# A change to a kernel

A Trainium2 kernel in raw Bass. Each change is traced through the code before it is run; then its result is given, and at the end why.

## The inputs

From the reference program:

~~~python
kernel_name = 'mk_adaln_attn_ffn_d1_seqx_r8_65ba74'
~~~

The reference program's inputs, by name, type and shape:

~~~text
x: float32 [4, 256, 256]
fside_BxSxS_0: float32 [4, 256, 256]
cond_512: float32 [4, 64]
L0_cond_w: float32 [256]
L0_cond_u: float32 [256]
L0_attn_Wq: float32 [256, 2048]
L0_attn_Wk: float32 [256, 512]
L0_attn_Wv: float32 [256, 512]
L0_attn_Wg: float32 [2048, 4]
L0_attn_Wd: float32 [512, 4]
L0_attn_Wo: float32 [2048, 256]
L0_cond2_w: float32 [256]
L0_cond2_u: float32 [256]
L0_ffn_gate_weight: float32 [64, 256]
L0_ffn_gate_up_weights: float32 [64, 256, 192]
L0_ffn_down_weights: float32 [64, 96, 256]
~~~

## The kernel

This version passes the check below. Parts that the changes do not touch are left out, as marked.

~~~python
from contextlib import ExitStack
import numpy as np
import concourse.bass as bass
from concourse import mybir
ALU = mybir.AluOpType
ACT = mybir.ActivationFunctionType
AX = mybir.AxisListType
F32 = mybir.dt.float32
F32R = mybir.dt.float32r
U32 = mybir.dt.uint32
I32 = mybir.dt.int32
SP_ENGINE = mybir.EngineType.SP
# ... lines 13 to 15 left out
P = 128
KIB = 1024
# ... lines 18 to 24 left out
def adaln_attn_ffn(nc, x_t, side_t, cond, wu_t, wq_l, wk_l, wv_l, wq_t, wv_t, wgd_l, wo_l, gw_t, experts, out):
    _, NB, CC, T = side_t.shape
    C = CC * P
    NT = NB * T
    NTB = NT // P
    TB = T // P
    HD = P
    H = wq_l.shape[2] // HD
    KV = wk_l.shape[2] // HD
    G = H // KV
    NE = gw_t.shape[2]
    EW = experts.shape[2]
    I2 = (EW - C) // CC
    I = I2 // 2
    TD = cond.shape[1]
    TOPK = 8
    SCALE = float(HD) ** -0.5
    NU = NB * KV
    RW = C + 4
    CAP = NT
    HALF = NT // 2
    R = P // 2
    MORE = P
    NMORE = CAP // R - 1
    NROW = 10
# ... lines 50 to 56 stand in the diff
    bias_d = nc.dram_tensor("bias_rows", [NB, KV, T], F32, kind="Internal").ap()
    empty_d = nc.dram_tensor("empty_rows", [NB, KV, T], F32, kind="Internal").ap()
    slot_d = nc.dram_tensor("slot_rows", [NE * CAP, RW], F32, kind="Internal").ap()
    pair_d = nc.dram_tensor("pair_rows", [NPAIR, C], F32, kind="Internal").ap()
    with ExitStack() as ctx:
        slab_base = [0]
        slab = ctx.enter_context(nc.sbuf_tensor("slab", [P, SLAB // 4], F32))
        base = nc.sbuf_base - SLAB
        def at(name, shape, off, dt=F32):
            return nc.alloc_sbuf_tensor_at(name, shape, dt, offset=base + off)
        def sem(name):
            return ctx.enter_context(nc.semaphore(name))
        ps = ctx.enter_context(nc.psum_tensor("ps", [P, 8, BANK], F32))
        o = 0
        def take(n):
            nonlocal o
            r = o
            o += n
            return r
# ... lines 76 to 101 left out
        gs = tiny("gs", [P, TB, KV])
# ... lines 103 to 136 left out
        wo_sb = at("wo_sb", [P, H, C], take(16 * KIB))
# ... lines 138 to 143 left out
        r3 = take(16 * KIB)
        row_off = take(3 * KIB)
        rows_off = [take(TOPK * RW * 4), r2 + 12 * KIB]
        spare = take(5 * KIB)
        assert o <= SLAB, o / KIB
        wT = at("wT", [P, H, C], r2)
        wvT = at("wvT", [P, KV, C], r2 + 16 * KIB)
# ... lines 151 to 164 left out
        lg0 = [at(f"lg0_{i}", [P, G, P], r3 + 6 * KIB * i) for i in range(2)]
        lg1 = [at(f"lg1_{i}", [P, G, T], r3 + 6 * KIB * i + 2 * KIB) for i in range(2)]
        oT = at("oT", [P, G, T], r3 + 12 * KIB)
        gmix = at("gmix", [KV, 2, C], row_off)
        brow = at("brow", [8, P], row_off + KIB + 512)
        bscan = at("bscan", [8, P], row_off + 2 * KIB)
        erow = at("erow", [8, P], row_off + 2 * KIB + 512)
        zero = at("zero", [P, RW], rows_off[0])
        rows = [at(f"rows{i}", [P, TOPK, RW], off) for i, off in enumerate(rows_off + [r3])]
# ... lines 174 to 176 left out
        rl, rrep, picked, rcomb, key = (at(n, [P, TB, NE], h0 + 2 * KIB + 512 * i)
                                        for i, n in enumerate(("rl", "rrep", "picked", "rcomb", "key")))
# ... lines 179 to 181 left out
        before = at("before", [P, 3, NE], row_off)
        e_base = at("e_base", [P, NE], row_off + 768)
        pair_slot = at("pair_slot", [P, NTB, TOPK], row_off + 1024, U32)
        rtop = at("rtop", [P, TB, TOPK], row_off + 1280)
        rmx = at("rmx", [P, TB], row_off + 1344)
        rs8 = at("rs8", [P, TB], row_off + 1376)
        ri8 = at("ri8", [P, TB], row_off + 1408)
        cond_b = at("cond_b", [P, NB * TD], k0)
        t_left, t_num, t_has = (at(n, [P, NE, NMORE], off) for n, off in (
            ("t_left", r1 + 12 * KIB), ("t_num", r1), ("t_has", h0)))
# ... lines 192 to 200 stand in the diff
        to_dump = at("to_dump", [P, (NE + MORE) // 2], take(384))
        dest = at("dest", [P, (NE + MORE) // 2], take(384), U32)
        assert o <= 24 * KIB
        o = spare
        t_off = at("t_off", [P, 2, MORE // 2], take(512), I32)
        t_rows = at("t_rows", [P, MORE], take(512), I32)
        aact = [at(f"aact{i}", [P, 2, I], off) for i, off in enumerate((aact0, take(2 * I * 4)))]
        row_size = (RW * 4 + 31) // 32 * 32
        xrow = [at(f"xrow{i}", [P, RW], take(row_size) if i < 3 else (i - 3) * row_size) for i in range(NROW)]
        assert (NROW - 3) * row_size <= 8 * KIB
# ... lines 211 to 217 stand in the diff
        ld_wgd, ld_wvt, ld_wtq = sem("ld_wgd"), sem("ld_wvt"), [sem(f"ld_wtq{i}") for i in range(4)]
        ld_cond, ld_wu, ld_gw, ld_wk, ld_wv, ld_wq, ld_wo = (
            sem(n) for n in ("ld_cond", "ld_wu", "ld_gw", "ld_wk", "ld_wv", "ld_wq", "ld_wo"))
        ident_ready = sem("ident_ready")
        gate_mix = sem("gate_mix")
        gmix_out, gmix_turned = sem("gmix_out"), sem("gmix_turned")
        gate_mix_out = sem("gate_mix_out")
        sig_ready = sem("sig_ready")
# ... lines 226 to 259 left out
        cols_read = sem("cols_read")
# ... lines 261 to 264 left out
        xt_done, xt_copied, gu_done, silu_done, act_ready, at_done, at_copied, dn_done, out_copied, dest_ready = (
            sem(n) for n in ("xt_done", "xt_copied", "gu_done", "silu_done", "act_ready", "at_done", "at_copied", "dn_done",
                             "out_copied", "dest_ready"))
        scattered = [sem(f"scattered{i}") for i in range(NOUT)]
# ... lines 269 to 282 left out
        job_no = {j: i for i, j in enumerate(jobs)}
# ... lines 284 to 289 left out
        def routed(u, step):
            return [b for b, r in enumerate(routed_from) if r + step == u]
# ... lines 292 to 297 left out
        def sent_in(u):
            return [t for t, r in enumerate(block_round) if r == u]
# ... lines 300 to 308 left out
        NDBL = len(SEQ)
        pair_ld = [[wts_ld[2 * r + h] for h in range(2)] for r in range(TOPK)]
        wts_landing = 16 * (PER // 2)
        pair_landing = wts_landing + 16
        GROUPS = [[d] for d in range(TOPK // 2)] + [[d, d + 1] for d in range(TOPK // 2, NDBL, 2)]
        NG = len(GROUPS)
        group_of = {d: g for g, ds in enumerate(GROUPS) for d in ds}
        FIRST_EXTRA = SEQ.index(FIXED)
# ... lines 317 to 322 stand in the diff
        late_two = free_scored + 7
        def two_kept(i):
            return wts[:, 2 * i * EW:2 * (i + 1) * EW].rearrange("p (e n) -> p e n", e=2)
# ... lines 326 to 332 stand in the diff
        def _(sp):
            by_batch = lambda a, b: a[:, :, b * T:(b + 1) * T]
            sp.dma_start(by_batch(vT, 0), side_t[:, 0]).then_inc(ld_side[0], 16)
            sp.dma_start(wu[:], wu_t).then_inc(ld_wu, 16)
            sp.dma_start(cond_b[:], cond.rearrange("(o b) d -> o (b d)", o=1).to_broadcast([P, NB * TD])).then_inc(ld_cond, 16)
            sp.dma_start(wgd_sb[:], wgd_l).then_inc(ld_wgd, 16)
            for i in range(KV):
                sp.dma_start(wT[:, i * G:(i + 1) * G], wq_t[:, i * G:(i + 1) * G]).then_inc(ld_wtq[i], 16)
# ... lines 341 to 350 left out
            for b in range(NB):
# ... lines 352 to 367 left out
                if b == 0:
                    sp.wait_ge(zeroed, 1)
                    first_rows = slot_d.rearrange("(e r) c -> r e c", e=NE)[0:R]
                    sp.dma_start(first_rows, zero[0:R].unsqueeze(1).to_broadcast([R, NE, RW])).then_inc(zeroed, 16)
            def load_two(i):
                sp.dma_start(two_kept(i), two_experts(i)).then_inc(wts_ld[2 * i // PER], 16)
            def load_rows(d, first):
                if d >= NROW:
                    sp.wait_ge(dest_ready, group_of[d - NROW] + 1)
                for h in range(2):
                    sp.dma_start(xrow[d % NROW][h * R:(h + 1) * R], slot_d[first[h], :]).then_inc(rows_ld[d % NROW], 16)
# ... lines 379 to 391 left out
            for d in range(NDBL):
# ... lines 393 to 398 left out
                if j < FIXED:
                    load_rows(d, [slice((2 * j + h) * CAP, (2 * j + h) * CAP + R) for h in range(2)])
                else:
# ... lines 402 to 404 left out
                    if m % AHEAD == 0:
                        _, r16 = nc.values_load_multi_w_load_instructions(
                            t_rows[0:1, 2 * m:2 * (m + AHEAD)], engines=[SP_ENGINE], min_val=0, max_val=NE * CAP - R,
# ... lines 408 to 410 left out
                    load_rows(d, [bass.ds(r, R) for r in base_of[m]])
            sp.wait_ge(dn_done, group_of[LAST_EXTRA] + 1)
            for r in range(TOPK):
                last = NDBL - TOPK // 2 + r // 2
                if r % 2 == 0:
                    for i in range(NOUT) if r == 0 else [last % NOUT]:
                        sp.wait_ge(scattered[i], 16 * len(range(i, last + 1, NOUT)))
# ... lines 418 to 430 left out
        def _(pool):
# ... lines 432 to 439 left out
            def cond_products(job):
# ... lines 441 to 443 left out
                nc.gpsimd.tensor_tensor(eukv[:], euk[:], vT[:, :, b * T:(b + 1) * T], ALU.mult).then_inc(cond_uv, 1)
# ... lines 445 to 455 left out
            def number_rows(t):
# ... lines 457 to 459 left out
                nc.gpsimd.iota(r[:, :, C + 1], pattern=[[NT, TOPK]], base=t, channel_multiplier=NTB,
# ... lines 461 to 463 left out
            def number_last_rows(t):
                r = rows[row_buf(t)]
                if t == LAST[1]:
                    pool.wait_ge(pt_done, 3 * NU)
                    nc.gpsimd.memset(r[:, :, C:RW], 0.0).then_inc(pad_set, 1)
# ... lines 469 to 471 left out
                nc.gpsimd.iota(r[:, :, C + 1], pattern=[[NT, TOPK]], base=t, channel_multiplier=NTB,
# ... lines 473 to 497 left out
            for u in range(NU):
# ... lines 499 to 511 left out
                if u == KV:
# ... lines 513 to 519 left out
                    nc.gpsimd.iota(i_off[:], pattern=[[R, NMORE]], base=R, channel_multiplier=0, allow_small_or_imprecise_dtypes=True)
                    nc.gpsimd.iota(ei_row[:], pattern=[[CAP, NE], [R, NMORE]], base=0, channel_multiplier=0,
# ... lines 522 to 527 left out
                    for r in rows[:2]:
                        nc.gpsimd.memset(r[:, :, C:RW], 0.0).then_inc(pad_set, 1)
# ... lines 530 to 538 left out
            number_last_rows(LAST[0])
            pool.wait_ge(ids_set, NTB)
            for j in range(TOPK):
                k = TOPK - 1 - j
                for i, t in enumerate(LAST):
                    pool.wait_ge(rows_x, t + 1)
                    pool.wait_ge(rows_w, TOPK * LAST[0] + 2 * j + i + 1)
                    nc.gpsimd.indirect_dma_start(
# ... lines 547 to 552 stand in the diff
                nc.gpsimd.indirect_dma_start(
                    out=pair_d, out_offset=bass.IndirectOffsetOnAxis(ap=dest[:, d:d + 1], axis=0),
                    in_=out_rows(d), in_offset=None, bounds_check=NPAIR - 1, oob_is_err=False).then_inc(scattered[d % NOUT], 16)
        @block.scalar
        def _(act):
            seq = [0]
            def link(ins):
                seq[0] += 1
                ins.then_inc(act_seq, 1)
                act.wait_ge(act_seq, seq[0])
            copy = lambda o_, i_, s=1.0: nc.scalar.activation(o_, i_, ACT.Copy, scale=s)
            def proj_hi_part(j):
# ... lines 565 to 568 left out
                if kind == "Q":
                    p3 = p.rearrange("p (m t) -> p m t", m=2)
                    copy(qh[:, 2 * h:2 * h + 2, :], p3[:, :, P:T], -SCALE)
                    copy(qf[:, 2 * h:2 * h + 2, :], p3[:, :, 0:P], -SCALE).then_inc(proj_hi, 1)
                elif kind == "K":
# ... lines 574 to 576 left out
                    copy(kf[:, 2 * h:2 * h + 2, :], p3[:, :, 0:P])
                    copy(kh[:, 2 * h:2 * h + 2, :], p3).then_inc(proj_hi, 1)
                elif kind == "V":
                    if h == 0:
                        copy(vf[i % 2][:, h, 0:BANK // 2], p[:, 0:BANK // 2]).then_inc(proj_hi, 1)
                    else:
                        copy(vf[i % 2][:, h, :], p)
                        copy(vh1[i % 2][:], p).then_inc(proj_hi, 1)
                elif kind == "G":
                    copy(gd[:], p[:, 0:TB * 2 * KV].rearrange("p (t e) -> p t e", t=TB)).then_inc(proj_hi, 1)
                    act.wait_ge(proj_lo, k + 1)
                    nc.scalar.activation(gs[:], ge[:], ACT.Exp).then_inc(gate_exp, 1)
                else:
                    if i > 0:
                        act.wait_ge(rows_stored, 32 * i)
                    copy(brow[:], p[0:8, 0:P]).then_inc(proj_hi, 1)
# ... lines 593 to 596 left out
            def h_hi_part(b):
                act.wait_ge(h_full, b + 1)
                copy(hh[:, b % 2], hf[:, b % 2]).then_inc(h_hi, 1)
            def normalise(u):
                act.wait_ge(recips, u + 1)
                for lg, c in ((lg0, 0), (lg1, G)):
                    for h in range(G):
                        t = lg[u % 2][:, h, :]
                        ins = copy(t, t, rinv[:, u % 2, c + h:c + h + 1])
# ... lines 606 to 633 left out
            def fill_rows(t):
# ... lines 635 to 640 left out
                copy(rows[row_buf(t)][:, :, 0:C], ps[:, turn_bank(t), 0:C].unsqueeze(1).to_broadcast([P, TOPK, C])).then_inc(rows_x, 1)
# ... lines 642 to 652 left out
            def wq_high(n):
                act.wait_ge(ld_wq, 16)
                w = slice(n * G * HD, (n + 1) * G * HD)
                copy(wqh[:, :, w], wq_raw[:, :, w]).then_inc(wq_hi, 1)
            act.wait_ge(gate_mix, 1)
            copy(gmix[:], ps[0:KV, 7, :].rearrange("p (s c) -> p s c", s=2)).then_inc(gmix_out, 1)
            act.wait_ge(gmix_turned, 1)
            copy(wgd[:].rearrange("p c (s n) -> p s c n", s=2),
# ... lines 661 to 663 left out
            for i, j in enumerate(first_projs[:4]):
# ... lines 665 to 676 left out
            for u in range(NU):
                n = u % KV
                early, late = round_parts(u)
                for i in range(3):
                    act.wait_ge(pt_done, 3 * u + i + 1)
                    copy(pt[i][:], ps[:, turned_bank[i], :]).then_inc(pt_copied, 1)
# ... lines 683 to 702 left out
                for i in range(2):
                    act.wait_ge(ot_done, 2 * u + i + 1)
                    copy(oT[:, :, i * P:(i + 1) * P], ps[:, 5 + i, :].rearrange("p (g q) -> p g q", g=G)).then_inc(ot_copied, 1)
# ... lines 706 to 724 left out
                        h_hi_part(jb)
            load_table(ACT.Sigmoid, 0)
            for i in range(TB):
                sig_block(i)
            load_table(ACT.Exp, 1)
            route_exp(NB - 1)
            for t in LAST:
                fill_rows(t)
            load_table(ACT.Silu, 2)
            def copy_turned(a):
                n = len(GROUPS[a])
# ... lines 736 to 748 stand in the diff
                act.wait_ge(dn_done, a + 1)
                act.wait_ge(dest_ready, a + 1)
                for x in GROUPS[a]:
                    if x >= NOUT:
                        act.wait_ge(scattered[x % NOUT], 16 * (x // NOUT))
# ... lines 754 to 760 stand in the diff
                    act.wait_ge(rows_ready, 1)
                nc.scalar.dma_start(two_kept(i), two_experts(i)).then_inc(wts_ld[2 * i // PER], 16)
            dn_off = {}
            def copy_down(g):
                for d in GROUPS[g]:
                    m = SEQ[d] - FIXED
                    if m < 0:
                        continue
                    if m == 0:
                        act.wait_ge(rows_ready, 1)
                        for i in range(LOADS):
                            act.wait_ge(wts_ld[i], wts_landing)
                        for i in range(3):
                            act.wait_ge(scattered[i], 16)
                    if m % AHEAD == 0:
                        _, o8 = nc.values_load_multi_w_load_instructions(
                            t_off[0:1, 1, m:m + AHEAD], engines=[ACT_ENGINE], min_val=0, max_val=(NE - 1) * EW,
                            skip_runtime_bounds_check_because="each is 0 or an expert's number times the width of its weights")
                        for k in range(AHEAD):
                            dn_off[m + k] = o8[k]
                    if m >= NCOPY:
                        act.wait_ge(dn_done, group_of[FIRST_EXTRA + m - NCOPY] + 1)
                    copy(copy_dn[m % NCOPY][0:I], wts[0:I, bass.ds(dn_off[m] + CC * I2, C)]).then_inc(dn_copied, 1)
            for k in range(NTB // 2):
# ... lines 785 to 801 stand in the diff
                        load_two(i)
                    next_two += 3
                elif g > 2:
                    for i in range(next_two, min(next_two + len(outs), FIXED)):
                        load_two(i)
                        next_two += 1
            for i in range(2):
                act.wait_ge(pe_folded, i + 1)
                copy(pairs[0][:, HB + 2 * i:HB + 2 * i + 2], ps[:, i, :].rearrange("p (b c) -> p b c", b=2)).then_inc(y_copied, 1)
        @block.vector
        def _(dve):
# ... lines 813 to 819 left out
            def cond_part(c, b, part):
# ... lines 821 to 830 left out
                elif part == 1:
                    dve.wait_ge(cond_exp, n + 1)
                    link(V.tensor_tensor(ekv[:], ek[:], v, ALU.mult))
                    for cc in range(CC):
                        dd = d(cc).to_broadcast([P, T])
                        V.tensor_tensor_scan(out=nf[:, cc, :], data0=dd, data1=ekv[:, cc, :], initial=0.0, op0=ALU.mult, op1=ALU.add)
                        ins = V.tensor_tensor_scan(out=df[:, cc, :], data0=dd, data1=ek[:, cc, :], initial=0.0, op0=ALU.mult, op1=ALU.add)
# ... lines 838 to 846 left out
                else:
                    dve.wait_ge(cond_sum, 2 * (n + 1))
                    if c == 0:
                        link(V.scalar_tensor_tensor(out=nf[:], in0=nf[:], scalar=ofac[:, b:b + 1], in1=df[:], op0=ALU.mult, op1=ALU.mult))
                        dve.wait_ge(sig_ready, b + 1)
                        V.tensor_tensor(hf[:, b % 2], nf[:], sig[:, :, b * T:(b + 1) * T], ALU.mult).then_inc(h_full, 1)
                    else:
                        link(V.scalar_tensor_tensor(out=sig[:, :, b * T:(b + 1) * T], in0=nf[:], scalar=ofac[:, b:b + 1], in1=df[:], op0=ALU.mult, op1=ALU.mult))
            def rev(a):
                return a[:, ::-1]
            def scan_back(c, b, cc):
                dd = decay[:, c, cc, b:b + 1].to_broadcast([P, T])
                V.tensor_tensor_scan(out=rev(nb_[:, cc, 0:T]), data0=dd, data1=rev(ekv[:, cc, :]), initial=0.0, op0=ALU.mult, op1=ALU.add)
                return V.tensor_tensor_scan(out=rev(db_[:, cc, 0:T]), data0=dd, data1=rev(ek[:, cc, :]), initial=0.0, op0=ALU.mult, op1=ALU.add)
            def join_scans(c, b, scanned):
                link(scanned)
                for cc in range(CC):
                    dd = decay[:, c, cc, b:b + 1]
                    V.scalar_tensor_tensor(out=nf[:, cc, :], in0=nb_[:, cc, 1:T + 1], scalar=dd, in1=nf[:, cc, :], op0=ALU.mult, op1=ALU.add)
                    ins = V.scalar_tensor_tensor(out=df[:, cc, :], in0=db_[:, cc, 1:T + 1], scalar=dd, in1=df[:, cc, :], op0=ALU.mult, op1=ALU.add)
# ... lines 867 to 870 left out
            def proj_lo_part(j):
# ... lines 872 to 875 left out
                if kind == "Q":
                    s_ = slice(2 * h, 2 * h + 2)
                    V.scalar_tensor_tensor(out=ql[:, s_, :], in0=p.rearrange("p (m t) -> p m t", m=2)[:, :, P:T], scalar=-SCALE,
                                           in1=f32(qh[:, s_, :]), op0=ALU.mult, op1=ALU.subtract).then_inc(proj_lo, 1)
# ... lines 880 to 888 left out
                elif kind == "G":
                    V.tensor_scalar(ge[:], gd[:, :, 0:KV], -1.0, SIG_CAP, ALU.mult, ALU.min).then_inc(proj_lo, 1)
                    dve.wait_ge(gate_exp, i + 1)
                    link(V.tensor_scalar(gs[:], gs[:], 1.0, None, ALU.add))
                    link(V.reciprocal(gs[:], gs[:]))
                    link(V.scalar_tensor_tensor(out=gs[:], in0=gs[:], scalar=FLT_MIN, in1=gs[:], op0=ALU.is_ge, op1=ALU.mult))
                    link(V.tensor_tensor(gb[:], gs[:], gd[:, :, KV:2 * KV], ALU.mult))
                    link(V.scalar_tensor_tensor(out=gs[:], in0=gb[:], scalar=FLT_MIN, in1=gb[:], op0=ALU.is_ge, op1=ALU.mult))
                    link(V.tensor_scalar(gb[:], gs[:], FLT_MIN, -BIG, ALU.is_ge, ALU.mult))
                    V.scalar_tensor_tensor(out=bneg[:].rearrange("p n t -> p t n"), in0=gb[:], scalar=BIG, in1=gs[:],
                                           op0=ALU.add, op1=ALU.subtract).then_inc(bias_ready, 1)
                else:
# ... lines 901 to 905 left out
                    V.tensor_scalar(erow[:], bscan[:], BIG / 2, 1.0 / T, ALU.is_ge, ALU.mult).then_inc(empty_ready, 1)
# ... lines 907 to 919 left out
            def row_sums(u):
                dve.wait_ge(exps, 3 * u + 3)
                link(V.scalar_tensor_tensor(out=rsum[:, u % 2, 0:G], in0=mneg[:, u % 2, 0:G], scalar=float(T - P) / BIG,
                                            in1=rsum[:, u % 2, 0:G], op0=ALU.mult, op1=ALU.add))
# ... lines 924 to 926 left out
            def route_h(b):
                dve.wait_ge(sig2_ready, b + 1)
                s_ = slice(b * T, (b + 1) * T)
                V.tensor_tensor(vT[:, :, s_], vT[:, :, s_], sig[:, :, s_], ALU.mult).then_inc(h2_full, 1)
# ... lines 931 to 934 left out
            def route_pick(b):
# ... lines 936 to 948 left out
                link(V.tensor_tensor(rrep[:], rl[:], picked[:], ALU.mult))
                link(V.tensor_reduce(rs8[:], rrep[:], AX.X, ALU.add))
                link(V.reciprocal(ri8[:], rs8[:]))
                link(V.tensor_tensor(rcomb[:], rrep[:], wide(ri8[:]), ALU.mult))
            def route_key(b):
# ... lines 954 to 957 left out
                link(V.tensor_tensor(key[:], key[:], picked[:], ALU.mult))
# ... lines 959 to 964 left out
            def route_rows(n):
# ... lines 966 to 971 left out
                for k in range(TOPK):
                    V.scalar_tensor_tensor(out=hit[:, k, :], in0=key[:, t, :], scalar=ktop[:, n, k:k + 1], in1=rcomb[:, t, :],
                                           op0=ALU.is_equal, op1=ALU.mult, accum_out=rows[n % 2][:, k, C:C + 1]).then_inc(rows_w, 1)
# ... lines 975 to 982 left out
            link(V.tensor_scalar(dfac[:], tf[:], 0.5, 0.5, ALU.mult, ALU.add))
            V.tensor_scalar(ofac[:], tf[:], 0.2, 0.8, ALU.mult, ALU.add)
            for c in range(2):
                for cc in range(CC):
                    ins = V.tensor_scalar(decay[:, c, cc, :], dfac[:], edec[:, c, cc:cc + 1], None, ALU.mult)
# ... lines 988 to 991 left out
            for acc, scanned in ((df, db_), (nf, nb_)):
                for cc in range(CC):
                    ins = V.scalar_tensor_tensor(out=acc[:, cc, :], in0=scanned[:, cc, 1:T + 1], scalar=decay[:, 0, cc, 0:1],
                                                 in1=acc[:, cc, :], op0=ALU.mult, op1=ALU.add)
# ... lines 996 to 1019 left out
            for u in range(NU):
# ... lines 1021 to 1060 left out
                if u == NU - 1:
                    dve.wait_ge(out_done, NB)
                    xs = xT[:, :, b * T:(b + 1) * T]
                    link(V.tensor_tensor(xs, ps[:, 7, :].rearrange("p (m t) -> p m t", m=CC), xs, ALU.add))
                elif n == KV - 1:
                    dve.wait_ge(out_done, b + 1)
                    xs = xT[:, :, b * T:(b + 1) * T]
                    V.tensor_tensor(xs, ps[:, 7, :].rearrange("p (m t) -> p m t", m=CC), xs, ALU.add).then_inc(x_added, 1)
# ... lines 1069 to 1085 left out
            def add_block(i):
                dve.wait_ge(out_done, NB + i + 1)
                xs = xT[:, :, last_cols(i)]
                V.tensor_tensor(xs, ps[:, i, 0:CC * P].rearrange("p (m t) -> p m t", m=CC), xs, ALU.add).then_inc(x_added, 1)
            def h2_block(i):
                dve.wait_ge(sig2_ready, NB + i)
                s_ = last_cols(i)
                V.tensor_tensor(vT[:, :, s_], vT[:, :, s_], sig[:, :, s_], ALU.mult).then_inc(h2_full, 1)
# ... lines 1094 to 1097 left out
            def slots_block(i):
# ... lines 1099 to 1102 left out
                link(V.tensor_tensor(key[:, i, :], key[:, i, :], picked[:, i, :], ALU.mult))
                link(V.max(ktop[:, LAST[i], :], key[:, i, :]))
                link(V.tensor_scalar(pair_slot[:, LAST[i], :], ktop[:, LAST[i], :], -1.0, None, ALU.add))
            def last_hit(m):
# ... lines 1107 to 1110 left out
                V.scalar_tensor_tensor(out=hit[:, m % TOPK, :], in0=key[:, i, :], scalar=ktop[:, n, k:k + 1], in1=rcomb[:, i, :],
                                       op0=ALU.is_equal, op1=ALU.mult, accum_out=rows[row_buf(n)][:, k, C:C + 1]).then_inc(rows_w, 1)
# ... lines 1113 to 1128 left out
            link(V.tensor_scalar(upper[:], iota_p[:], float(R), float(R), ALU.is_ge, ALU.mult))
            link(V.tensor_tensor(row_in[:], iota_p[:], upper[:], ALU.subtract))
            link(V.tensor_scalar(row_back[:], row_in[:], -1.0, float(R - 1), ALU.mult, ALU.add))
# ... lines 1132 to 1134 left out
            part = lambda h: slice(h * R, (h + 1) * R)
# ... lines 1136 to 1138 left out
            link(V.tensor_scalar(to_dump[:, 0:FIXED], valid[:, 0:FIXED], 1.0, dump_p[:, 0:1], ALU.is_lt, ALU.mult))
            V.tensor_tensor(t_left[:], cnt.unsqueeze(2).to_broadcast([P, NE, NMORE]),
                            i_off[:].unsqueeze(1).to_broadcast([P, NE, NMORE]), ALU.subtract).then_inc(cols_read, 1)
            dve.wait_ge(cols_read, 1)
            def tile_table(step):
                if step == 0:
                    V.tensor_scalar(t_num[:], t_left[:], float(R), None, ALU.min)
                    link(V.tensor_scalar(t_has[:], t_left[:], 0.0, None, ALU.is_gt))
                elif step == 1:
                    V.tensor_tensor_scan(out=flat(t_left[:]), data0=ones[:, 0:1].to_broadcast([P, NE * NMORE]), data1=flat(t_has[:]),
                                         initial=0.0, op0=ALU.mult, op1=ALU.add)
                    link(V.tensor_tensor(ei_row[:], t_num[:], ei_row[:], ALU.add))
                    link(V.tensor_tensor(t_left[:], t_left[:], t_has[:], ALU.mult))
                elif step < 5:
                    of = (ei_row, t_num, ei_off)[step - 2]
                    link(V.scalar_tensor_tensor(out=flat(t_has[:]), in0=flat(t_left[:]), scalar=tile_no[:, 0:1], in1=flat(of[:]),
                                                op0=ALU.is_equal, op1=ALU.mult, accum_out=t_cols[:, step - 2:step - 1]))
                    if step == 4:
                        V.tensor_copy(t_has[:, 0, 0:1], t_cols[:, 0:1]).then_inc(cols_ready, 1)
                else:
# ... lines 1159 to 1165 left out
                    V.tensor_scalar(to_dump[:, FIXED:FIXED + EXTRA], valid[:, FIXED:FIXED + EXTRA], 1.0, dump_p[:, 0:1], ALU.is_lt,
                                    ALU.mult).then_inc(cols_read, 1)
            def copy_turned_rows(g):
                n = len(GROUPS[g])
                dve.wait_ge(xt_done, g + 1)
                if g >= len(xg):
                    dve.wait_ge(gu_done, g - len(xg) + 1)
                V.tensor_copy(xg[g % len(xg)][:, 0:n].rearrange("p k a t -> p (k a t)"), ps[:, g % 2, 0:n * C]).then_inc(xt_copied, 1)
            def find_rows(g):
                if GROUPS[g][0] == FIRST_EXTRA:
                    dve.wait_ge(cols_read, 2)
                for d in GROUPS[g]:
                    j = SEQ[d]
                    V.tensor_copy(wcol[:, d:d + 1], xrow[d % NROW][:, C:C + 1])
                    ins = V.scalar_tensor_tensor(out=dest[:, d:d + 1], in0=xrow[d % NROW][:, C + 1:C + 2], scalar=valid[:, j:j + 1],
                                                 in1=to_dump[:, j:j + 1], op0=ALU.mult, op1=ALU.add)
                ins.then_inc(dest_ready, 1)
            def weigh(u):
                dve.wait_ge(silu_done, u + 1)
# ... lines 1185 to 1192 stand in the diff
                for d in GROUPS[g]:
                    m = SEQ[d] - FIXED
                    if m < 0:
                        continue
                    if m == 0:
                        dve.wait_ge(rows_ready, 1)
                        for i in range(LOADS):
                            dve.wait_ge(wts_ld[i], wts_landing)
                    if m % AHEAD == 0:
                        _, o8 = nc.values_load_multi_w_load_instructions(
                            t_off[0:1, 1, m:m + AHEAD], engines=[DVE_ENGINE], min_val=0, max_val=(NE - 1) * EW,
                            skip_runtime_bounds_check_because="each is 0 or an expert's number times the width of its weights")
                        for k in range(AHEAD):
                            gu_off[m + k] = o8[k]
                    if m >= NCOPY:
                        dve.wait_ge(gu_done, group_of[FIRST_EXTRA + m - NCOPY] + 1)
# ... lines 1209 to 1224 stand in the diff
                    tile_table(0)
                    tile_table(1)
                elif g == 1:
                    tile_table(2)
                    tile_table(3)
                elif g == 2:
                    tile_table(4)
            for r in range(TOPK):
# ... lines 1233 to 1238 left out
        def _(pe):
# ... lines 1240 to 1243 left out
            T_ = lambda o_, i_, n=P: nc.tensor.transpose(o_, i_, ident[0:n, 0:n])
            pe.wait_ge(ld_wgd, 16)
            for m in range(H):
                if m % G == 0:
                    pe.wait_ge(ld_wtq[m // G], 16)
                nc.tensor.matmul(ps[0:KV, 7, 0:C], wgd_sb[:, m, :], wT[:, m, :], start=(m == 0), stop=(m == H - 1))
            pe.wait_ge(ld_wvt, 16)
            for m in range(KV):
                ins = nc.tensor.matmul(ps[0:KV, 7, C:2 * C], wgd_sb[:, H + m, :], wvT[:, m, :], start=(m == 0), stop=(m == KV - 1))
# ... lines 1253 to 1255 left out
            for j in range(2 * CC):
                ins = T_(ps[:, 6, j * KV:(j + 1) * KV], gmix[:, j // CC, j % CC * P:(j % CC + 1) * P], KV)
            ins.then_inc(gmix_turned, 1)
            def proj(j):
# ... lines 1260 to 1273 left out
                elif kind == "B":
                    pe.wait_ge(bias_ready, b + 1)
                    ins = T_(p[0:8, 0:P], bneg[:].rearrange("p n t -> p (n t)"))
# ... lines 1277 to 1325 left out
            def turn_probs(u):
                for i in range(3):
# ... lines 1328 to 1332 left out
                    for h in range(G):
                        src = lg0[u % 2][:, h, :] if i == 0 else lg1[u % 2][:, h, (i - 1) * P:i * P]
                        ins = T_(ps[:, turned_bank[i], h * P:(h + 1) * P], src)
# ... lines 1336 to 1408 left out
            def turn_block(t, u):
# ... lines 1410 to 1412 left out
                for cc in range(CC):
                    ins = T_(ps[:, turn_bank(t), cc * P:(cc + 1) * P], vT[:, cc, t * P:(t + 1) * P])
# ... lines 1415 to 1449 left out
            def turn_tokens(src, k, done):
                for t in range(2):
                    for cc in range(CC):
                        ins = T_(ps[:, 6 + k % 2, (t * CC + cc) * P:(t * CC + cc + 1) * P],
# ... lines 1454 to 1457 left out
            for i, t in enumerate(LAST):
# ... lines 1459 to 1467 left out
            pe.wait_ge(cols_read, 1)
            pe.wait_ge(x2_copied, NTB // 2)
            off_of = {}
            def turn_rows(g):
                if g >= 2:
                    pe.wait_ge(xt_copied, g - 1)
                for k, d in enumerate(GROUPS[g]):
                    pe.wait_ge(rows_ld[d % NROW], 32 * (d // NROW + 1))
                    for cc in range(CC):
                        ins = T_(ps[:, g % 2, (k * CC + cc) * P:(k * CC + cc + 1) * P], xrow[d % NROW][:, cc * P:(cc + 1) * P])
                ins.then_inc(xt_done, 1)
            def turn_act(a):
# ... lines 1480 to 1489 stand in the diff
                    m = SEQ[d] - FIXED
                    if m == 0:
                        pe.wait_ge(rows_ready, 1)
                        for i in range(LOADS):
                            pe.wait_ge(wts_ld[i], wts_landing)
                    if 0 <= m and m % AHEAD == 0:
                        _, o8 = nc.values_load_multi_w_load_instructions(
                            t_off[0:1, 0, m:m + AHEAD], engines=[PE_ENGINE], min_val=0, max_val=(NE - 1) * EW,
                            skip_runtime_bounds_check_because="each is 0 or an expert's number times the width of its weights")
# ... lines 1499 to 1506 stand in the diff
                        pe.wait_ge(wts_ld[2 * j // PER], wts_landing)
                    else:
                        m = j - FIXED
                        pe.wait_ge(gu_copied, m + 1)
                    for cc in range(CC):
                        for h in range(2):
                            if j < FIXED:
                                w = (2 * j + h) * EW + cc * I2
                                moving = wts[:, w:w + I2]
                            elif h == 0:
# ... lines 1517 to 1523 stand in the diff
                pe.wait_ge(at_copied, a + 1)
                if a >= 2:
                    pe.wait_ge(out_copied, a - 1)
                for k, d in enumerate(GROUPS[a]):
                    j = SEQ[d]
                    if j >= FIXED:
                        m = j - FIXED
                        pe.wait_ge(dn_copied, m + 1)
                    for h in range(2):
                        if j < FIXED:
                            w = (2 * j + h) * EW + CC * I2
                            moving = wts[0:I, w:w + C]
                        elif h == 0:
                            moving = wts[0:I, bass.ds(off_of[m] + CC * I2, C)]
                        else:
                            moving = copy_dn[m % NCOPY][0:I, :]
                        ins = nc.tensor.matmul(ps[h * R:(h + 1) * R, 6 + a % 2, k * C:(k + 1) * C], aT[a % 2][0:I, k, h * R:(h + 1) * R], moving,
                                               start=True, stop=True)
                ins.then_inc(dn_done, 1)
# ... lines 1543 to 1563 stand in the diff
            for r in range(-1, TOPK):
                if r >= 0:
                    pe.wait_ge(pair_ld[r][1], pair_landing)
                for i in range(2):
                    terms = x2tm if r < 0 else pairs[r]
                    ins = nc.tensor.matmul(ps[:, i, :], ident[:], terms[:, HB + 2 * i:HB + 2 * i + 2].rearrange("p b c -> p (b c)"),
                                           start=(r < 0), stop=(r == TOPK - 1))
                    if r == TOPK - 1:
# ... lines 1572 to 1591 left out
def kernel(**inputs):
# ... lines 1593 to 1609 left out
    for i, (shape, dtype) in enumerate(_OUTS):
# ... lines 1611 to 1615 left out
~~~

## The check

Each version is built for the chip and then run in the instruction-level simulator with its race detector on. The run must end, and the outputs must be finite and agree with the reference within bounds. A version can fail by a data race, a semaphore race, a deadlock, NaN or inf, wrong values, a read of memory that it has not written, or a refusal by the build. The simulator fills memory that was never written with NaN and refuses most reads of bytes that still belong to an earlier tile. The race detector takes semaphore waits and drains, with what follows from them, as order. Queue order serves between TensorE's matmuls and transposes, except in the row-tile case below; on another engine it does not order a compute instruction's write after an earlier compute instruction's read, whatever the distance. It also counts as data races, when nothing orders them, two engines on one PSUM bank and 32-partition quadrant, reads included; two matmuls from different row tiles of one tiling mode into one bank and quadrant; and two Pool instructions in which different Q7 cores both read or both write the same 16 partitions, the cores being counted from each operand's start partition. A wait on an engine's compute instruction covers its earlier compute instructions. Most reads of SBUF or PSUM bytes last written under another tensor's name are refused, padding included.

## Change 1, to the kernel above

~~~diff
--- before.py
+++ after.py
@@ -50,7 +50,7 @@
     NCOPY = 4
     LOADS = 16
     PER = NE // LOADS
-    NOUT = 6
+    NOUT = 8
     NPAIR = NT * TOPK
     assert C == 256 and T == 256 and G == 4 and NTB == 8 and TOPK == 8
     assert NE + (NT * TOPK - NE) // R <= NE + MORE and NE % (2 * LOADS) == 0
@@ -192,9 +192,9 @@
         wts = at("wts", [P, NE * EW], w_off)
         x2tm = at("x2tm", [P, NTB, C], 8 * KIB)
         o = 16 * KIB
-        xg = [at(f"xg{i}", [P, 2, CC, P], off) for i, off in enumerate((take(2 * KIB), take(2 * KIB), r3 + 10 * KIB, rows_off[0] + NOUT * KIB))]
+        xg = [at(f"xg{i}", [P, 2, CC, P], off) for i, off in enumerate((take(2 * KIB), take(2 * KIB), r3 + 10 * KIB, rows_off[0] + (NOUT - 2) * KIB))]
         wcol = at("wcol", [P, (NE + MORE) // 2], take(384))
-        sact = at("sact", [P, 2, I], take(2 * I * 4))
+        sact = [at(f"sact{i}", [P, 2, I], off) for i, off in enumerate((take(2 * I * 4), row_off + 2 * KIB))]
         aact0 = take(2 * I * 4)
         aT = [at(f"aT{i}", [P, 2, P], off) for i, off in enumerate((take(KIB), r3 + 15 * KIB))]
         valid = at("valid", [P, (NE + MORE) // 2], take(384))
@@ -211,7 +211,7 @@
         copy_gu = [at(f"copy_gu{i}", [P, CC * I2], r3 + i * CC * I2 * 4) for i in range(NCOPY)]
         copy_dn = [at(f"copy_dn{i}", [P, C], r3 + NCOPY * CC * I2 * 4 + i * KIB) for i in range(NCOPY)]
         assert o <= spare + 5 * KIB
-        eout = at("eout", [P, NOUT, C], rows_off[0])
+        eout_pair = [at(f"eout{i}", [P, 2, C], off) for i, off in enumerate([rows_off[0] + 2 * i * KIB for i in range(NOUT // 2 - 1)] + [row_off])]
         eout_first = at("eout_first", [P, 3, C], r3 + 12 * KIB)
         pairs = [at(f"pairs{r}", [P, NTB, C], w_off + 8 * KIB * r) for r in range(TOPK)]
         ld_side, ld_x = [sem(f"ld_side{b}") for b in range(NB)], sem("ld_x")
@@ -317,6 +317,7 @@
         LAST_EXTRA = FIRST_EXTRA + EXTRA - 1
         ROUNDS = [[g] for g in range(TOPK // 2)] + [[g, g + 1] for g in range(TOPK // 2, NG, 2)]
         NR = len(ROUNDS)
+        round_of = {g: r for r, gs in enumerate(ROUNDS) for g in gs}
         TABLE_AT = 5
         IDLE = (5, 2, 3, 2)
         AHEAD = 8
@@ -326,7 +327,13 @@
         def two_experts(i):
             return experts[2 * i:2 * i + 2].rearrange("e p n -> p e n")
         def out_rows(d):
-            return eout_first[:, d] if d < 3 else eout[:, d % NOUT]
+            return eout_first[:, d] if d < 3 else eout_pair[d % NOUT // 2][:, d % 2]
+        PLAIN = 8
+        def gu_bank(u):
+            return 2 + u % 2 if u < PLAIN else (5, 2, 3)[(u - PLAIN) % 3]
+        def gu_before(u):
+            return u - 2 if u < PLAIN else u - 3
+        PACED = range(TOPK // 2, NR - 3)
         block = ctx.enter_context(nc.Block())
         HB = NTB // 2
         @block.sync
@@ -547,6 +554,9 @@
                         out=slot_d, out_offset=bass.IndirectOffsetOnAxis(ap=pair_slot[:, t, k:k + 1], axis=0),
                         in_=rows[row_buf(t)][:, k, :], in_offset=None).then_inc(last_sent[j], 16)
             for d in range(NDBL):
+                r = round_of[group_of[d]]
+                if r in PACED and group_of[d] == ROUNDS[r][0]:
+                    pool.wait_ge(dn_done, ROUNDS[r + 1][-1] + 1)
                 pool.wait_ge(out_copied, group_of[d] + 1)
                 if d >= NOUT:
                     pool.wait_ge(scattered[d % NOUT], 16 * (d // NOUT))
@@ -736,13 +746,13 @@
                 act.wait_ge(at_done, a + 1)
                 if a >= 2:
                     act.wait_ge(dn_done, a - 1)
-                copy(aT[a % 2][0:I, 0:n, :], ps[0:I, 4 + a % 2, 0:n * P].rearrange("p (k t) -> p k t", k=n)).then_inc(at_copied, 1)
+                copy(aT[a % 2][0:I, 0:n, :], ps[0:I, 4, a % 2 * 2 * P:(a % 2 * 2 + n) * P].rearrange("p (k t) -> p k t", k=n)).then_inc(at_copied, 1)
             def silu(u):
                 n = len(GROUPS[u])
                 act.wait_ge(gu_done, u + 1)
-                if u >= 1:
-                    act.wait_ge(act_ready, u)
-                nc.scalar.activation(sact[:, 0:n, :], ps[:, 2 + u % 2, 0:n * I2].rearrange("p (k i) -> p k i", k=n)[:, :, 0:I],
+                if u >= 2:
+                    act.wait_ge(act_ready, u - 1)
+                nc.scalar.activation(sact[u % 2][:, 0:n, :], ps[:, gu_bank(u), 0:n * I2].rearrange("p (k i) -> p k i", k=n)[:, :, 0:I],
                                      ACT.Silu).then_inc(silu_done, 1)
             def copy_out(a):
                 d, n = GROUPS[a][0], len(GROUPS[a])
@@ -754,7 +764,7 @@
                 if n == 1:
                     copy(out_rows(d), ps[:, 6 + a % 2, 0:C]).then_inc(out_copied, 1)
                 else:
-                    copy(eout[:, d % NOUT:d % NOUT + n, :], ps[:, 6 + a % 2, 0:n * C].rearrange("p (k c) -> p k c", k=n)
+                    copy(eout_pair[d % NOUT // 2][:], ps[:, 6 + a % 2, 0:n * C].rearrange("p (k c) -> p k c", k=n)
                          ).then_inc(out_copied, 1)
             def load_two(i):
                 if i == free_kept:
@@ -785,17 +795,17 @@
                 act.wait_ge(x2_turned, k + 1)
                 copy(x2tm[:, 2 * k:2 * k + 2, :], ps[:, 6 + k % 2, :].rearrange("p (t c) -> p t c", t=2)).then_inc(x2_copied, 1)
             next_two = late_two
-            for g in range(NR + 2):
+            for g in range(NR + 3):
                 us = ROUNDS[g - 1] if 1 <= g <= NR else []
-                outs = ROUNDS[g - 2] if g >= 2 else []
-                for a in outs:
-                    copy_turned(a)
+                outs = ROUNDS[g - 2] if 2 <= g < NR + 2 else []
                 for u in us:
                     silu(u)
                 for a in outs:
+                    copy_turned(a)
+                for a in outs:
+                    copy_down(a)
+                for a in ROUNDS[g - 3] if g >= 3 else []:
                     copy_out(a)
-                for u in us:
-                    copy_down(u)
                 if g == 2:
                     act.wait_ge(last_sent[TOPK - 1], 16 * len(LAST))
                     for i in range(next_two, next_two + 3):
@@ -1185,8 +1195,8 @@
                 if u >= 2:
                     dve.wait_ge(at_done, u - 1)
                 for k, d in enumerate(GROUPS[u]):
-                    ins = V.scalar_tensor_tensor(out=aact[u % 2][:, k, :], in0=sact[:, k, :], scalar=wcol[:, d:d + 1],
-                                                 in1=ps[:, 2 + u % 2, k * I2 + I:(k + 1) * I2], op0=ALU.mult, op1=ALU.mult)
+                    ins = V.scalar_tensor_tensor(out=aact[u % 2][:, k, :], in0=sact[u % 2][:, k, :], scalar=wcol[:, d:d + 1],
+                                                 in1=ps[:, gu_bank(u), k * I2 + I:(k + 1) * I2], op0=ALU.mult, op1=ALU.mult)
                 ins.then_inc(act_ready, 1)
             gu_off = {}
             def copy_gate_up(g):
@@ -1209,16 +1219,16 @@
                     V.tensor_copy(copy_gu[m % NCOPY][:], wts[:, bass.ds(gu_off[m], CC * I2)]).then_inc(gu_copied, 1)
             for g in range(NR + 1):
                 ins_ = ROUNDS[g] if g < NR else []
-                for x in ins_:
-                    copy_turned_rows(x)
-                    find_rows(x)
                 us = ROUNDS[g - 1] if g else []
                 for k in range(max(len(us), len(ins_))):
+                    if k < len(ins_):
+                        copy_turned_rows(ins_[k])
+                        copy_gate_up(ins_[k])
                     if k < len(us):
                         dve.wait_ge(dest_ready, us[k] + 1)
                         weigh(us[k])
-                    if k < len(ins_):
-                        copy_gate_up(ins_[k])
+                for x in ins_:
+                    find_rows(x)
                 if g == TABLE_AT:
                     tile_table(5)
                 if g == 0:
@@ -1480,10 +1490,8 @@
                 pe.wait_ge(act_ready, a + 1)
                 if a >= 2:
                     pe.wait_ge(at_copied, a - 1)
-                if a == TABLE_AT:
-                    pe.wait_ge(cols_read, 2)
                 for k in range(len(GROUPS[a])):
-                    ins = T_(ps[0:I, 4 + a % 2, k * P:(k + 1) * P], aact[a % 2][:, k, :])
+                    ins = T_(ps[0:I, 4, (a % 2 * 2 + k) * P:(a % 2 * 2 + k + 1) * P], aact[a % 2][:, k, :])
                 ins.then_inc(at_done, 1)
             def gate_up(u):
                 for d in GROUPS[u]:
@@ -1499,8 +1507,10 @@
                         for k in range(AHEAD):
                             off_of[m + k] = o8[k]
                 pe.wait_ge(xt_copied, u + 1)
-                if u >= 2:
-                    pe.wait_ge(act_ready, u - 1)
+                if u == PLAIN:
+                    pe.wait_ge(cols_read, 2)
+                if gu_before(u) >= 0:
+                    pe.wait_ge(act_ready, gu_before(u) + 1)
                 for k, d in enumerate(GROUPS[u]):
                     j = SEQ[d]
                     if j < FIXED:
@@ -1517,7 +1527,7 @@
                                 moving = wts[:, bass.ds(off_of[m] + cc * I2, I2)]
                             else:
                                 moving = copy_gu[m % NCOPY][:, cc * I2:(cc + 1) * I2]
-                            ins = nc.tensor.matmul(ps[h * R:(h + 1) * R, 2 + u % 2, k * I2:(k + 1) * I2],
+                            ins = nc.tensor.matmul(ps[h * R:(h + 1) * R, gu_bank(u), k * I2:(k + 1) * I2],
                                                    xg[u % len(xg)][:, k, cc, h * R:(h + 1) * R], moving, start=(cc == 0), stop=(cc == CC - 1))
                 ins.then_inc(gu_done, 1)
             def down(a):
@@ -1543,21 +1553,22 @@
             def keep_clock(n):
                 for _ in range(n):
                     nc.tensor.matmul(ps[:, 5, :], ident[:], x2tm[:, 0:2, :].rearrange("p t c -> p (t c)"), start=True, stop=True)
-            for g in range(NR + 2):
-                outs = ROUNDS[g - 2] if g >= 2 else []
+            for g in range(NR + 3):
                 if g < len(IDLE):
                     keep_clock(IDLE[g])
-                for x in ROUNDS[g] if g < NR else []:
-                    turn_rows(x)
-                for a in outs:
+                xs = ROUNDS[g] if g < NR else []
+                us = ROUNDS[g - 1] if 1 <= g <= NR else []
+                for k in range(max(len(xs), len(us))):
+                    if k < len(xs):
+                        turn_rows(xs[k])
+                    if k < len(us):
+                        gate_up(us[k])
+                for a in ROUNDS[g - 2] if 2 <= g < NR + 2 else []:
                     turn_act(a)
-                for u in ROUNDS[g - 1] if 1 <= g <= NR else []:
-                    gate_up(u)
-                for a in outs:
+                for a in ROUNDS[g - 3] if g >= 3 else []:
                     down(a)
                 if g == TABLE_AT:
                     pe.wait_ge(cols_ready, 1)
-                    pe.wait_ge(at_copied, g - 1)
                     for k in range(3):
                         ins = T_(ps[:, 5, k * P:(k + 1) * P], t_cols[:, k:k + 1].to_broadcast([P, P]))
                     ins.then_inc(cols_turned, 1)
~~~

### Trace

1. Hunks in order.
- NOUT goes from 6 to 8, which gives 8 `scattered` semaphores.
- `xg[3]` is at `rows_off[0] + (NOUT - 2) * KIB`. `sact` becomes two buffers, the second at `row_off + 2 KiB`.
- `eout` becomes `eout_pair`: three 2 KiB pairs at `rows_off[0]`, one at `row_off`.
- New `round_of`, `gu_bank` (banks 2, 3, later 5, 2, 3), `gu_before`, `PACED`.
- Pool: a paced wait on `dn_done` before some scatters.
- ACT: `copy_turned` reads bank 4 only, in halves. `silu` uses `sact[u % 2]` and waits one group later. `copy_out` writes `eout_pair`. Order is silu, copy_turned, copy_down, then copy_out at g-3.
- DVE: `weigh` uses the new bank and buffer. `copy_gate_up` moves before `weigh`, and `find_rows` to the round's end.
- PE: `turn_act` writes bank 4 in halves and loses the `cols_read` wait. `gate_up` gets the new bank and waits. The loop gets a third stage, and `at_copied` is dropped before the table transposes.

2. Space. C = 256, so RW = 260 and `rows_off[0]` holds 8*260*4 = 8320 bytes. Pairs 0, 1, 2 take 0-6143 and `xg[3]` takes 6144-8191, its old place. Pair 3 takes `row_off` 0-2047. `sact[1]` starts at 2048 of a 3072-byte area, so it fits for I up to 128. No overlap among the new names.

3. Does pair 3 overwrite `pair_slot` (`row_off` + 1024..1279) while the last slot scatters still use it? Pair 3 is first written by group [6, 7]. Its ACT instruction follows the g == 2 wait `act.wait_ge(last_sent[TOPK - 1], 16 * len(LAST))`, which names the last of the eight semaphores. Order would also come from SP waiting for every scatter before it loads rows from `slot_d`; those lines (379 to 398) are left out. The row data depend on those scatters, but this step does not settle it. It stays open, with no verdict on it.

4. Output slots. Group [4, 5] goes to pair 2, [6, 7] to pair 3, [8, 9] to pair 0, [10, 11] to pair 1. d = 3 is `eout_pair[1][:, 1]`. For d = 11 the wait is `scattered[3]` >= 16, which is d = 3's scatter. For d = 12 it is `scattered[4]` >= 16, d = 4's. Both ACT and Pool count `x // NOUT` with the same NOUT. SP's final sums use `range(i, last + 1, NOUT)` and follow. This closes.

5. Gate-up banks. u = 6 has bank 2, 7 has bank 3, 8 has bank 5, 9 has bank 2, 10 has bank 3, 11 has bank 5. u = 9 waits `act_ready` >= 7, so group 6 is weighed. u = 10 waits for 8, group 7. u = 11 waits for 9, group 8. `weigh` itself waits `silu_done`, so ACT's read is covered too. u = 8 takes bank 5 after the table transposes, and `pe.wait_ge(cols_read, 2)` puts it after DVE's table step. Groups 8 and 9 form round 6 and are multiplied in PE round 7; the transposes are in PE round 5. This closes.

6. `sact`. silu(u) waits `act_ready` >= u-1, i.e. group u-2 weighed, which was the last reader of `sact[u % 2]`. Closed by `act.wait_ge(act_ready, u - 1)`.

7. Deadlock in the new order? Take a middle round g.
- PE: turn_rows(x0), gate_up(u0), turn_rows(x1), gate_up(u1), turn_act of g-2, down of g-3.
- DVE `copy_gate_up(x0)` waits for `gu_done` of group x0-2 = u0. gate_up(u0) needs `xt_copied` and `gu_copied` from DVE round g-1 and `act_ready` of u0-3, all earlier.
- ACT `copy_turned(a)` waits `dn_done` for a-2, in round g-3. PE issues that down after both turn_acts, which wait only for `at_copied` of a-2. No cycle.
- ACT `copy_down` waits for down of g-3, whose `out_copied` need is ACT's previous round.
- SP: d reuses d-10, five groups back, whose `find_rows` is at least one DVE round earlier.
- Pool: round r's scatter waits down of round r+1. That down needs copy_out of round r, which needs scatters four groups back, round r-2. No cycle.

8. Bank 4. The write is `ps[0:I, 4, (a % 2 * 2 + k) * P:...]` and the read is `ps[0:I, 4, a % 2 * 2 * P:...]`. Columns for even a are 0-255, for odd a 256-511, disjoint but in one bank and the same partitions. Before, even and odd groups had banks 4 and 5. What keeps PE's transpose of group a away from ACT's copy of group a-1?
- `turn_act(a)` waits `act_ready` >= a+1 and `at_copied` >= a-1. The latter covers copies of groups 0..a-2 only.
- Trip: PE round 6 runs `turn_act(4)` then `turn_act(5)`. After `turn_act(4)` raises `at_done` to 5, ACT may start `copy_turned(4)`, reading bank 4 columns 0-255. `turn_act(5)` waits `act_ready` >= 6 and `at_copied` >= 4 and then writes bank 4 columns 256-511.

9. Could another chain order these? `act_ready` 6 comes from `weigh(5)`, which waits `silu_done` 6. silu(5) runs in ACT round 5, before `copy_turned(4)` of ACT round 6. `weigh(5)` also waits `at_done` >= 4, which is group 3. Neither depends on `copy_turned(4)`. In the other direction, `copy_turned(4)` waits `at_done` >= 5, `dn_done` >= 3, and the silus of groups 6 and 7 precede it; gate_up of 6 and 7 stands before `turn_act(5)` on PE. So ACT's copy of group 4 is ordered neither before nor after PE's transpose of group 5. The body of `turn_act` is printed whole.

10. By the Trainium skill's PSUM page, a TensorE write and a ScalarE read on one bank and quadrant collide even at disjoint columns, so half-bank separation does not help. Each later pair-round repeats this. Singles show it as well: `turn_act(1)` waits only `act_ready` >= 2, with no `at_copied` wait, while `copy_turned(0)` may still read.

11. Remaining: the dropped `at_copied` wait before the table transposes. Bank 5 now holds only `keep_clock` products beforehand, written by PE itself, so PE queue order serves. This closes.

12. Weighing. Steps 4 to 7 and 11 close, and step 3 is open but not shown to fail. Steps 8 to 10 leave two engines on bank 4, same quadrants, unordered by any wait, starting in the first groups and present on every schedule. Values would stay right in a simulator without timing overlap and nothing hangs, so the forecast is a race detector report on PSUM bank 4.

Verdict before the run: it fails with a data race (chance of passing: 4 in 100).

### Result

The version failed with a data race.

~~~text
PsumBankConflict: PSUM bank conflict (core 0): PE WRITE(ps) and the earlier Activation READ(ps) both use PSUM bank 4, partitions 0-31, and nothing orders them: the earlier instruction is Activation instruction #500 and engine PE is only synchronized with Activation instructions through #499.
Prior Instruction I-3103 : ACT Activation wait:S[at_done]>=1 out=[dt.float32@aT0_164_set:[[256, 96], [1, 128]]] in=[dt.float32@ps_set+2048:[[4096, 96], [1, 128]], 0, 1, 0] func=ActivationFunctionType.Copy  update:S[at_copied]++1
Current Instruction I-8143 :  PE Matmult wait:S[act_ready]>=2 out=[dt.float32@ps_set+2304:[[4096, 96], [1, 128]]] in=[dt.float32@ident_52_set:[[128, 128], [1, 128]], dt.float32@aact1_172_set:[[192, 128], [1, 96]]] start_tensor_calc=True stop_tensor_calc=True is_transpose=True tile_size=(128, 128) tile_position=(0, 0)  update:S[at_done]++1
~~~

## Trying a fix

Steps 8 to 10 found this: `turn_act(1)`, whose transpose waits `act_ready` >= 2, writes bank 4 at byte offset 2304 beside the `copy_turned(0)` read at 2048. Waiting on each previous group's copy would deadlock pairs through `dn_done`; both engines must therefore hand bank 4 over once per round.

~~~diff
--- before.py
+++ after.py
@@ -744,5 +744,5 @@
             def copy_turned(a):
                 n = len(GROUPS[a])
-                act.wait_ge(at_done, a + 1)
+                act.wait_ge(at_done, ROUNDS[round_of[a]][-1] + 1)
                 if a >= 2:
                     act.wait_ge(dn_done, a - 1)
@@ -1489,6 +1489,6 @@
             def turn_act(a):
                 pe.wait_ge(act_ready, a + 1)
-                if a >= 2:
-                    pe.wait_ge(at_copied, a - 1)
+                if a >= 1:
+                    pe.wait_ge(at_copied, ROUNDS[round_of[a]][0])
                 for k in range(len(GROUPS[a])):
                     ins = T_(ps[0:I, 4, (a % 2 * 2 + k) * P:(a % 2 * 2 + k + 1) * P], aact[a % 2][:, k, :])
~~~

ACT reads bank 4 only after the round's last transpose, and PE writes it again only after every copy of the previous round. The new waits could deadlock, but the `down` products that those copies need stand in an earlier PE round, and a pair's second transpose waits for no copy of its own round. Left-out lines may still hide another fault, notably over `pair_slot`. Passing is likely. Chance of passing: 79 in 100.

The patched version passed the check.

The run confirms that the two edited waits order bank 4 without a deadlock; the patched version was not run on a chip. They cure the fault. Given up is overlap: a copy of one group no longer runs beside its neighbour's transpose. "byte offset 2304" is wrong: `[4096, 96]` steps a 16 KiB partition, so offsets count float32 elements. "must" is too strong: by the printed waits, issuing `down` of group a-2 between the pair's transposes of groups a and a+1 would remove that deadlock.

## Why change 1 failed

The deciding rule is that two engines on one bank and 32-partition quadrant conflict, whatever the columns, when nothing orders them. It comes from the check and from the Trainium skill's PSUM page, which measures a TensorE write colliding with a ScalarE read and wrong data being read. Before the change neighbouring groups alternated banks, so a wait two groups back was enough. A chip would be harmed whenever the two accesses overlap in time.

The trace in hindsight. The forecast was right. Step 8 decided it, and step 10 named the reported pair.
Step 1 says that the PE loop "gets a third stage", but it already ran at g, g-1 and g-2; `down` at g-3 is a fourth.
Step 7 has one false statement and others that hold only in later rounds. The turn_acts "wait only for `at_copied` of a-2", but `pe.wait_ge(act_ready, a + 1)` stands there too. "d reuses d-10, five groups back" fails for d = 10, in group 7, which reuses the row buffer of d = 0, in group 0, seven back. Its "four groups back, round r-2" likewise fails for d = 8 (group 6 against group 0, six back). None of these creates a cycle.
Step 3 rested on left-out lines. The patched version keeps pair 3 at `row_off` and passed, so the check found no fault there; the deadlock question of step 7 is settled likewise.

To carry over. When buffers that alternated between two PSUM banks are packed into halves of one bank, recount every wait that was two groups back: accesses of two engines to one 32-partition quadrant of that bank, reads included, must be ordered, whichever half each touches.
